# A change to a kernel

A Trainium2 kernel in raw Bass. Each change is traced through the code before it is run; then its result is given, and at the end why.

## The inputs

From the reference program:

~~~python
kernel_name = 'mk_hybrid_d1_jaxref_r8_01a65c'
~~~

The reference program's inputs, by name, type and shape:

~~~text
L0_attn_a_x: float32 [2, 2048, 128]
L0_attn_b_qkv_w: float32 [128, 384]
L0_attn_b_c1: float32 []
L0_attn_b_c2: float32 []
L0_attn_b_conv1_w: float32 [4, 1, 3]
L0_attn_b_gn_g: float32 [4]
L0_attn_b_gn_b: float32 [4]
L0_attn_b_conv2_w: float32 [1, 4, 3]
L0_attn_b_conv2_b: float32 [1]
L0_attn_b_ch_w1: float32 [128, 32]
L0_attn_b_ch_b1: float32 [32]
L0_attn_b_ch_w2: float32 [32, 128]
L0_attn_b_ch_b2: float32 [128]
L0_attn_b_proj_w: float32 [128, 128]
L0_attn_b_proj_b: float32 [128]
L0_ffn_wqkv: float32 [2, 128, 1536]
L0_ffn_q_scale: float32 [2, 64]
L0_ffn_k_scale: float32 [2, 64]
L0_ffn_wo: float32 [2, 512, 128]
L0_ffn_ln_g: float32 [2, 128]
L0_ffn_ln_b: float32 [2, 128]
L0_ffn_w1: float32 [2, 128, 682]
L0_ffn_b1: float32 [2, 682]
L0_ffn_w2: float32 [2, 341, 128]
L0_ffn_b2: float32 [2, 128]
~~~

## The kernel

This version passes the check below. Parts that the changes do not touch are left out, as marked.

~~~python
from collections import namedtuple
from contextlib import ExitStack
import numpy as np
import concourse.bass as bass
from concourse import mybir
F32 = mybir.dt.float32
BF16 = mybir.dt.bfloat16
F32R = mybir.dt.float32r
ALU = mybir.AluOpType
ACT = mybir.ActivationFunctionType
AX = mybir.AxisListType
NB, N, D = 2, 2048, 128
NT = N // 128
# ... lines 14 to 18 left out
NCH = NB * N // CH
# ... lines 20 to 24 left out
NC = 2 * NCH
# ... lines 26 to 28 left out
class Waiter:
# ... lines 30 to 32 left out
    def wait_ge(self, sem, value):
        if value > 0 and self.stood.get(id(sem), 0) < value:
            self.stood[id(sem)] = value
            self.e.wait_ge(sem, value)
def build(nc, a, out):
    ctx = ExitStack()
    with ctx:
        def sb(name, shape, dt=F32):
            return ctx.enter_context(nc.sbuf_tensor(name, shape, dt))
        sem_names = (
            "ld_cst ld_x0 ld_x1 ld_x2 ld_x3 ld_mk ld_small ld_ffw ld_attw ld_w2 s_out "
            "end_pe end_act end_dve end_pool "
            "in_tr in_x c_dve "
            "pl_hi pl_hi_dve pl_lo_dve pl_lo_pool ln_cen ln_sq ln_var ln_ln ln_rs ln_put ln_hi ln_lo "
            "sa_tr sa_tok sa_sc sa_ex sa_hi sa_lo sa_z sa_n sa_pv sa_out "
            "w_hi w_lo w_g w_2h w_2l w_c w_1h w_1l w_bm w_bb "
            "tb_ld tb_sc ys_l sl_hi sl_lo ys_f sf_hi sf_lo "
            "la_pj la_sq la_ss la_rn la_qn la_ta la_tc la_rp la_hi la_hp la_lo la_ht la_lt la_mx la_mr "
# ... lines 51 to 57 stand in the diff
        HL = sb("HL", [128, NB, N], F32R)
        wqh = sb("wqh", [128, 2, 3 * NH * DH], F32R)
        wql = sb("wql", [128, 2, 3 * NH * DH], F32R)
        wo = sb("wo", [128, 2, 4, D])
        w1h = sb("w1h", [128, 2, 2 * HID], F32R)
        w1l = sb("w1l", [128, 2, 2 * HID], F32R)
        w2h = sb("w2h", [114, 2, 3, D], F32R)
        w2l = sb("w2l", [114, 2, 3, D], F32R)
        wb = sb("wb", [128, 3 * D])
        wp = sb("wp", [128, D])
        cw1 = sb("cw1", [128, 32])
        cw2 = sb("cw2", [32, D])
        cst = sb("cst", [128, 7, 128])
        cenr = sb("cenr", [128, 128], F32R)
        mk = sb("mk", [128, 2, 512], BF16)
        eye = sb("eye", [128, 512], BF16)
        idb = sb("idb", [128, 128], BF16)
# ... lines 75 to 79 left out
        ident, cen, avg, sdn, sup, edn, eup = (cst[:, i, :] for i in range(7))
        eps_ap = cstv[:, 0:1]
        PS = ctx.enter_context(nc.psum_tensor("PS", [128, 8, 512], F32))
# ... lines 83 to 88 left out
        with x_scope:
            x1 = x_scope.enter_context(nc.sbuf_tensor("x1", [128, NB, N], F32))
# ... lines 91 to 94 left out
            with ExitStack() as sc:
                BS = Names(ntok=arena(sc, [NT, 128]), nf=[arena(sc, [128]) for _ in range(3)],
# ... lines 97 to 99 left out
            with ExitStack() as sc:
                TT = NB * NT
                BW = Names(st=arena(sc, [5, NB * NT]), dd=[arena(sc, [4, 128]) for _ in range(3)],
# ... lines 103 to 109 left out
            with ExitStack() as sc:
                BO = Names(ob=[arena(sc, [4, 128]) for _ in range(8)])
            with ExitStack() as sc:
                BL = Names(sq=arena(sc, [NH * 2, DH]), qn=arena(sc, [NH * 2, DH]),
# ... lines 114 to 118 left out
                           PT=[arena(sc, [2, 512]) for _ in range(2)], rc=[arena(sc, [2, 4, 1]) for _ in range(2)],
# ... lines 120 to 122 left out
            with ExitStack() as over:
                over.enter_context(nc.sbuf_tensor("under", [128, UNDER], F32))
                with ExitStack() as sc:
                    BR = Names(w1=arena(sc, [2, 2 * HID]), w1g=arena(sc, [2, 2 * HID]))
                with ExitStack() as sc:
                    BV = Names(wce=arena(sc, [258]), wceh=arena(sc, [258], F32R), wcel=arena(sc, [258], F32R))
# ... lines 129 to 131 left out
        def chunk(t, c):
            return t[:, c // 4, (c % 4) * CH:(c % 4 + 1) * CH]
# ... lines 134 to 152 left out
        def pe_end(e):
            e.e.drain().then_inc(S.end_pe, 1)
        def act_end(e):
            e.e.drain().then_inc(S.end_act, 1)
        def dve_end(e):
            e.e.drain().then_inc(S.end_dve, 1)
        def pool_end(e):
            e.e.drain().then_inc(S.end_pool, 1)
        def others_ended(e, stage):
            for s in (S.end_pe, S.end_act, S.end_dve, S.end_pool):
                e.wait_ge(s, stage)
# ... lines 164 to 167 left out
        def load_sp(e):
            xd = a["L0_attn_a_x"].rearrange("b (t p) d -> p (b t) d", p=128)
            e.e.dma_start(cst[:, :, :], a["c_f32"]).then_inc(S.ld_cst, 16)
            for i, s in enumerate((S.ld_x0, S.ld_x1, S.ld_x2, S.ld_x3)):
                e.e.dma_start(B0.xtok[:, 8 * i:8 * i + 8, :], xd[:, 8 * i:8 * i + 8, :]).then_inc(s, 16)
            e.e.dma_start(B0.mkf, a["c_mask"]).then_inc(S.ld_mk, 16)
            for i, n in enumerate(("L0_ffn_q_scale", "L0_ffn_k_scale")):
                e.e.dma_start(qks[:, :, i, :],
                              a[n].rearrange("(o l) d -> o l d", o=1).to_broadcast([128, 2, DH])).then_inc(S.ld_small, 16)
            for dst, src in small:
                e.e.dma_start(dst, src).then_inc(S.ld_small, 16)
            for l in range(2):
                e.e.dma_start(BR.w1[:, l, :], a["L0_ffn_w1"][l]).then_inc(S.ld_ffw, 16)
        def load_pe(e):
            e.wait_ge(S.ld_cst, 16)
            for g in range(8):
                e.wait_ge((S.ld_x0, S.ld_x1, S.ld_x2, S.ld_x3)[g // 2], 16)
                for j in range(4):
                    mm = e.e.transpose(PS[:, g, j * 128:(j + 1) * 128], B0.xtok[:, 4 * g + j, :], ident)
                mm.then_inc(S.in_tr, 1)
            pe_end(e)
        def load_dve(e):
            e.wait_ge(S.ld_cst, 16)
            e.e.tensor_copy(idb[:, :], ident)
# ... lines 192 to 196 left out
            for g in range(8):
                e.wait_ge(S.in_tr, g + 1)
                e.e.tensor_copy(chunk(x1, g), PS[:, g, :])
# ... lines 200 to 205 left out
            dve_end(e)
# ... lines 207 to 210 left out
        def plain_act(e, src, k):
            for c in range(0, NCH, 2):
                e.e.copy(chunk(HH, c), chunk(src, c)).then_inc(S.pl_hi, 1)
        def plain_dve(e, src, k):
            for c in range(1, NCH, 2):
                e.e.tensor_copy(chunk(HH, c), chunk(src, c)).then_inc(S.pl_hi_dve, 1)
                e.wait_ge(S.pl_hi_dve, 4 * k + c // 2 + 1)
                e.e.tensor_tensor(chunk(HL, c), chunk(src, c), chunk(HH, c).bitcast(F32),
                                  ALU.subtract).then_inc(S.pl_lo_dve, 1)
        def plain_pool(e, src, k):
            for c in range(0, NCH, 2):
                e.wait_ge(S.pl_hi, 4 * k + c // 2 + 1)
                e.e.tensor_tensor(chunk(HL, c), chunk(src, c), chunk(HH, c).bitcast(F32),
                                  ALU.subtract).then_inc(S.pl_lo_pool, 1)
        def layernorm_pe(e, k, B, ready, first_bank0=lambda c: None):
            for c in range(NCH + 2):
                if c < NCH:
# ... lines 228 to 232 left out
                    e.e.matmul(PS[:, cen_bank(c), :], cenr[:, :], chunk(HH, c), start=True, stop=False)
                    e.e.matmul(PS[:, cen_bank(c), :], cenr[:, :], chunk(HL, c), start=False,
                               stop=True).then_inc(S.ln_cen, 1)
                if c >= 2:
# ... lines 237 to 240 left out
                    e.e.matmul(PS[:, var_bank(c - 2), :], avg, B.sq[(c - 2) % 3], start=True,
                               stop=True).then_inc(S.ln_var, 1)
        def layernorm_act(e, k, B):
            for c in range(NCH + 2):
                if c < NCH:
# ... lines 246 to 249 left out
                    e.e.activation(B.sq[c % 3], PS[:, cen_bank(c), :], ACT.Square).then_inc(S.ln_sq, 1)
                if 2 <= c < NCH + 2:
# ... lines 252 to 255 left out
                    e.e.activation(B.rs[(c - 2) % 3], PS[:, var_bank(c - 2), :], ACT.Ln, bias=eps_ap).then_inc(S.ln_ln, 1)
                    e.wait_ge(S.ln_ln, n + 1)
                    e.e.activation(B.rs[(c - 2) % 3], B.rs[(c - 2) % 3], ACT.Exp, scale=-0.5).then_inc(S.ln_rs, 1)
        def normed_pe(e, stage, k, j):
            others_ended(e, stage)
# ... lines 261 to 266 left out
            pe_end(e)
        def normed_act(e, stage, k, j, src):
            others_ended(e, stage)
            plain_act(e, src, j)
            layernorm_act(e, k, BN)
            act_end(e)
        def normed_dve(e, stage, k, j, src, twice, more=lambda e: None):
            others_ended(e, stage)
            plain_dve(e, src, j)
            more(e)
            for c in range(NCH):
                e.wait_ge(S.ln_rs, NCH * k + c + 1)
                e.e.tensor_tensor(chunk(yT, c), PS[:, cen_bank(c), :], BN.rs[c % 3], ALU.mult).then_inc(S.ln_put, 1)
                if twice is not None:
                    e.wait_ge(S.ln_put, NCH * k + c + 1)
                    e.e.tensor_copy(chunk(HH, c), chunk(yT, c)).then_inc(S.ln_hi, 1)
            dve_end(e)
        def normed_pool(e, stage, k, j, src, twice):
            others_ended(e, stage)
            plain_pool(e, src, j)
            if twice is not None:
                for c in range(NCH):
                    e.wait_ge(S.ln_hi, NCH * twice + c + 1)
                    e.e.tensor_tensor(chunk(HL, c), chunk(yT, c), chunk(HH, c).bitcast(F32),
                                      ALU.subtract).then_inc(S.ln_lo, 1)
            pool_end(e)
        def self_attention_sp(e, stage):
            others_ended(e, stage)
# ... lines 295 to 305 left out
        def self_attention_pe(e, stage):
            others_ended(e, stage)
            for b in range(NB):
                for g in range(4):
                    e.wait_ge(S.sa_out, 4 * b)
                    for j in range(4):
                        t = 4 * g + j
                        mm = e.e.transpose(PS[:, 4 + g, j * 128:(j + 1) * 128], yT[:, b, t * 128:(t + 1) * 128], ident)
                    mm.then_inc(S.sa_tr, 1)
                for m in range(NT + 2):
                    for h in range(2):
                        if m < NT:
# ... lines 318 to 320 left out
                            for j in range(2):
                                ms = slice(m * 128, (m + 1) * 128)
                                ns = slice((2 * h + j) * 512, (2 * h + j + 1) * 512)
                                mm = halves(e.e, PS[:, 2 * h + j, :], HH[:, b, ms], HL[:, b, ms], HH[:, b, ns], HL[:, b, ns])
                            mm.then_inc(S.sa_sc, 1)
                        if m >= 2:
# ... lines 327 to 332 left out
                            for j in (2 * h, 2 * h + 1):
# ... lines 334 to 337 left out
                                mm = e.e.matmul(o, BS.nl[k], BS.Eh[k][:, js], start=False, stop=(q == NT - 1))
                            if h == 1:
                                mm.then_inc(S.sa_pv, 1)
            pe_end(e)
        def self_attention_act(e, stage):
            others_ended(e, stage)
            for t in range(NTT):
                m = t % NT
                for h in range(2):
# ... lines 347 to 355 left out
                    e.e.copy(BS.Eh[m % 3][:, h * 1024:(h + 1) * 1024], BS.E[h]).then_inc(S.sa_hi, 1)
                if t in (4, 12):
                    l = t // 8
                    e.wait_ge(S.ld_attw, 32 * (l + 1))
                    e.e.copy(wqh[:, l, :], BS.stage).then_inc(S.w_hi, 1)
                if t in (18, 22):
                    l = (t - 16) // 4
                    e.wait_ge(S.ld_w2, 16 * 6)
                    e.e.copy(w2h[:, l, 0:2, :], raw_w2(l)[0:114, 0:2, :])
                    e.e.copy(w2h[0:CW[2], l, 2, :], raw_w2(l)[0:CW[2], 2, :]).then_inc(S.w_2h, 1)
            act_end(e)
        def self_attention_dve(e, stage):
            others_ended(e, stage)
            for b in range(NB):
# ... lines 370 to 396 left out
                for j in range(4):
                    dst = x1[:, b, j * 512:(j + 1) * 512]
                    e.e.tensor_tensor(dst, PS[:, 4 + j, :], dst, ALU.add).then_inc(S.sa_out, 1)
            dve_end(e)
        def self_attention_pool(e, stage):
            others_ended(e, stage)
# ... lines 403 to 415 left out
            pool_end(e)
# ... lines 417 to 434 left out
        def layers_sp(e, stage, u, k):
            others_ended(e, stage - 1)
            hi = lambda i: TS * u + i
            def shifted(ys, C, sem):
                b, n0 = C % NCH // 4, C % 4 * CH
                e.e.dma_start(ys[0:64, :], yT[0:64, b, n0:n0 + CH]).then_inc(sem, 16)
                if n0:
                    e.e.dma_start(ys[64:128, :], yT[64:128, b, n0 - 1:n0 + CH - 1]).then_inc(sem, 16)
                else:
                    e.e.dma_start(ys[64:128, 0:1], cstv[64:128, 2:3]).then_inc(sem, 16)
                    e.e.dma_start(ys[64:128, 1:CH], yT[64:128, b, 0:CH - 1]).then_inc(sem, 16)
            def shift_for_attention(C):
                e.wait_ge(S.sl_lo, NC * u + C)
                if C >= NCH:
                    e.wait_ge(S.ff_out, NC * u + C - NCH + 1)
                shifted(BL.ysl, C, S.ys_l)
            def shift_for_feed_forward(C):
                e.wait_ge(S.ff_nf, NC * u + C)
# ... lines 453 to 472 left out
            def turn(i, part, to, ready, sem):
# ... lines 474 to 477 left out
                e.wait_ge(sem, turned(u, i))
                e.e.dma_start(to[:, :, :, 64 + c0:192 + c0].rearrange("p x c q -> p (x c) q"), part,
                              transpose=True).then_inc(sem, 16)
                if i % RQ == RQ - 1 and i % NT < NT - 1:
                    e.e.dma_start(to[:, 1, :, 0:64], part[64:128, NH * DH:], transpose=True).then_inc(sem, 16)
            tables(0)
            tables(1)
            e.wait_ge(S.ln_put, NCH * k + 1)
            shift_for_attention(0)
            others_ended(e, stage)
            for s in range(STEPS):
                if s + 2 < TS:
                    tables(s + 2)
                if 0 <= s - 2 < TS:
                    turn(s - 2, BL.qh, BL.H, S.la_hi, S.la_ht)
                    turn(s - 2, BL.ql, BL.L, S.la_lo, S.la_lt)
                    own(s - 2)
                if chunk_at(s, -3):
                    shift_for_attention(chunk_at(s, -3))
                if chunk_at(s, 7) is not None:
# ... lines 498 to 503 stand in the diff
            rows = (slice(0, 64), slice(64, 128))
            def first_weights():
                e.wait_ge(S.w_g, 2)
                e.wait_ge(S.ld_small, 16 * (len(small) + 2))
                for l in range(2):
                    for x in range(2):
                        e.e.matmul(PS[:, 4 + 2 * l + x, 0:HID], cen, BR.w1g[:, l, HID * x:HID * x + HID], start=True,
                                   stop=True).then_inc(S.w_c, 1)
                for l in range(2):
                    for i in range(6):
                        s0, wd = HID * (i // 3) + C0[i % 3], CW[i % 3]
                        mm = e.e.matmul(PS[0:wd, 3, 6 * l + i:6 * l + i + 1], BR.w1[:, l, s0:s0 + wd],
                                        vec[:, 2 + l:3 + l], start=True, stop=True)
                mm.then_inc(S.w_bm, 1)
            def project(i):
                l = tile(i)[0]
# ... lines 520 to 523 left out
                for x in range(2):
                    xs = slice(x * 512, (x + 1) * 512)
                    mm = halves(e.e, PS[:, x, :], h, hl, wqh[:, l, xs], wql[:, l, xs])
                mm.then_inc(S.la_pj, 1)
# ... lines 528 to 534 left out
            def maxima(i):
# ... lines 536 to 544 left out
                for c in range(4):
                    for w in range(2):
                        for s in range(2):
                            mm = e.e.matmul(PS[rows[w], 2 + s, 128 * c:128 * c + 128],
# ... lines 549 to 551 left out
                mm.then_inc(S.la_mx, 1)
# ... lines 553 to 573 left out
            def take_off_maxima(i):
                e.wait_ge(S.la_mr, hi(i) + 1)
                for s in range(2):
                    for c in range(4):
                        mm = e.e.matmul(PS[:, 4 + s, 128 * c:128 * c + 128],
                                        BL.mx[i % 2][:, 4 * s + c:4 * s + c + 1].to_broadcast([128, 128]), idb[:, :],
                                        start=False, stop=True, skip_group_check=True)
                mm.then_inc(S.la_s, 1)
            def gather(i):
# ... lines 583 to 589 left out
                for h in range(NH):
                    for w in range(2):
                        V = (BL.vs if w == 0 else BL.va)[i % 2]
                        qs = slice(128 * (h // 2) + 64 * w, 128 * (h // 2) + 64 * w + 64)
                        mm = e.e.matmul(PS[rows[w], 6 + h // 4, 65 * (h % 4):65 * (h % 4) + 65], BL.PT[i % 2][:, h % 2, qs],
                                        V[:, h, :], start=True, stop=True, skip_group_check=True)
                mm.then_inc(S.la_d, 1)
            def turn_result(i):
                e.wait_ge(S.la_ot, hi(i) + 1)
                o = BL.o.rearrange("p b h d -> p (b h d)")
                for j in range(4):
                    mm = e.e.transpose(PS[:, 7, j * 128:(j + 1) * 128], o[:, j * 128:(j + 1) * 128], ident)
                mm.then_inc(S.la_ox, 1)
            def project_out(i):
# ... lines 604 to 609 left out
                for j in range(4):
                    mm = e.e.matmul(PS[:, 5, 0:128], wo[:, l, j, :], BL.ot[:, j, :], start=(j == 0), stop=(j == 3))
                mm.then_inc(S.la_po, 1)
            def fed_banks_free(s):
# ... lines 614 to 617 left out
                if chunk_at(s, 16) is not None:
                    e.wait_ge(S.ff_out, NC * u + chunk_at(s, 16) + 1)
                if chunk_at(s, 13) is not None:
                    e.wait_ge(S.ff_hf, 3 * (NC * u + chunk_at(s, 13)) + 2)
                if chunk_at(s, 14) is not None:
                    e.wait_ge(S.ff_hf, 3 * (NC * u + chunk_at(s, 14)) + 3)
                if chunk_at(s, 10) is not None:
                    e.wait_ge(S.ff_nf, NC * u + chunk_at(s, 10) + 1)
            def first(C, i, x, bank, sem):
# ... lines 627 to 631 left out
                halves(e.e, PS[0:CW[i], bank, :], w1h[:, l, cs], w1l[:, l, cs], fed(HH, C), fed(HL, C)).then_inc(sem, 1)
            def centred(C, bank):
# ... lines 634 to 636 left out
                e.e.matmul(PS[:, bank, :], cenr[:, :], fed(HH, C), start=True, stop=False)
                e.e.matmul(PS[:, bank, :], cenr[:, :], fed(HL, C), start=False, stop=True).then_inc(S.ff_cen, 1)
            def variance(C, bank):
                e.wait_ge(S.ff_sq, NC * u + C + 1)
                e.e.matmul(PS[:, bank, :], avg, BF.sq, start=True, stop=True).then_inc(S.ff_var, 1)
            def second(C, bank):
                l = C // NCH
                e.wait_ge(S.w_2l, 2)
                for i in range(3):
                    e.wait_ge(S.ff_lo, 3 * (NC * u + C) + i + 1)
                    wd = slice(0, CW[i])
                    mm = halves(e.e, PS[:, bank, :], w2h[wd, l, i, :], w2l[wd, l, i, :], hidden(HH, i), hidden(HL, i),
                                more=i > 0, stop=i == 2)
                mm.then_inc(S.ff_m2, 1)
# ... lines 651 to 654 left out
                    first(chunk_at(s, 11), 0, 1, 6, S.ff_g)
                if chunk_at(s, 12) is not None:
                    first(chunk_at(s, 12), 2, 1, 6, S.ff_g)
                if chunk_at(s, 13) is not None:
                    first(chunk_at(s, 13), 0, 0, 6, S.ff_l)
                if chunk_at(s, 10) is not None:
                    variance(chunk_at(s, 10), 6)
            def feed_bank_7(s):
                if chunk_at(s, 9) is not None:
                    centred(chunk_at(s, 9), 5)
                if s >= 4:
                    e.wait_ge(S.la_oe, hi(min(s - 4, TS - 1)) + 1)
                if chunk_at(s, 11) is not None:
                    first(chunk_at(s, 11), 1, 1, 7, S.ff_g)
                if chunk_at(s, 16) is not None:
                    second(chunk_at(s, 16), 7)
                if chunk_at(s, 13) is not None:
# ... lines 672 to 677 stand in the diff
                    scores(s - 3)
                    take_off_maxima(s - 3)
                if on(4):
                    turn_result(s - 4)
                feed_bank_6(s)
                if on(0):
                    project(s)
                if on(2):
                    values(s - 2)
                feed_bank_7(s)
                if u == 0 and s == 0:
                    first_weights()
                late = chunk_at(s, 9) is not None
                if on(4) and not late:
                    project_out(s - 4)
                if on(2):
                    maxima(s - 2)
                if on(4) and late:
                    project_out(s - 4)
                if on(3):
                    gather(s - 3)
            A, B, Z = NC - 3, NC - 2, NC - 1
            last = hi(TS - 1) + 1
            e.wait_ge(S.la_oe, last)
            e.wait_ge(S.la_ot, last)
            e.wait_ge(S.ff_ev, evicted(u, B, 1))
            second(A, 7)
            first(B, 2, 1, 6, S.ff_g)
            first(B, 0, 0, 3, S.ff_l)
            first(B, 1, 0, 2, S.ff_l)
            e.wait_ge(S.la_qn, last)
# ... lines 709 to 728 stand in the diff
                for l in range(2):
                    for x in range(2):
                        e.wait_ge(S.w_c, 2 * l + x + 1)
                        e.e.copy(w1h[:, l, HID * x:HID * x + HID], PS[:, 4 + 2 * l + x, 0:HID]).then_inc(S.w_1h, 1)
            def squares(i):
                e.wait_ge(S.la_ss, hi(i - 1) + 1)
                e.wait_ge(S.la_pj, hi(i) + 1)
                e.e.activation(BL.sq, PS[:, 0:2, :].rearrange("p x (h d) -> p (x h) d", d=DH), ACT.Square).then_inc(S.la_sq, 1)
            def rnorms(i):
                ss = BL.ss[:, i % 2, :]
                e.wait_ge(S.la_ss, hi(i) + 1)
                e.e.activation(ss[:, 16:32], ss[:, 0:16], ACT.Ln, bias=cstv[:, 3:4]).then_inc(S.la_rn, 1)
                e.wait_ge(S.la_rn, 2 * hi(i) + 1)
                e.e.activation(ss[:, 16:32], ss[:, 16:32], ACT.Exp, scale=-0.5).then_inc(S.la_rn, 1)
            def high(i):
                e.wait_ge(S.la_rp, 2 * hi(i) + 2)
                e.wait_ge(S.la_ht, turned(u, i))
                e.wait_ge(S.la_lo, hi(i))
                e.e.copy(BL.qh, BL.ta[i % 2].rearrange("p a b -> p (a b)")).then_inc(S.la_hi, 1)
            def high_there(i):
# ... lines 749 to 751 left out
                e.e.copy(PS[:, 2:4, :].rearrange("p a b -> p (a b)"), BL.qh).then_inc(S.la_hp, 1)
            def copy_values(i):
# ... lines 754 to 758 left out
                e.e.copy(BL.va[i % 2][:, :, 0:DH], PS[:, 4, :].rearrange("p (h d) -> p h d", d=DH)).then_inc(S.la_va, 1)
# ... lines 760 to 764 left out
            def copy_result(i):
                e.wait_ge(S.la_ox, hi(i) + 1)
                e.wait_ge(S.la_po, hi(i))
                e.e.copy(BL.ot.rearrange("p c q -> p (c q)"), PS[:, 7, :]).then_inc(S.la_oe, 1)
            def high_for_attention(C):
# ... lines 770 to 773 left out
                e.e.copy(attended(HH, C), BL.ysl).then_inc(S.sl_hi, 1)
            def high_for_feed_forward(C):
# ... lines 776 to 779 left out
                e.e.copy(fed(HH, C), BL.ysf).then_inc(S.sf_hi, 1)
            def square(C, bank):
# ... lines 782 to 784 left out
                e.e.activation(BF.sq, PS[:, bank, :], ACT.Square).then_inc(S.ff_sq, 1)
            def deviation(C, bank):
                G = NC * u + C
                e.wait_ge(S.ff_var, G + 1)
                e.wait_ge(S.ff_nf, G)
                e.e.activation(PS[:, bank, :], PS[:, bank, :], ACT.Ln, bias=eps_ap).then_inc(S.ff_ln, 1)
                e.wait_ge(S.ff_ln, G + 1)
                e.e.activation(PS[:, bank, :], PS[:, bank, :], ACT.Exp, scale=-0.5).then_inc(S.ff_rs, 1)
            def high_normed(C):
                G = NC * u + C
                e.wait_ge(S.ff_nf, G + 1)
                e.e.copy(fed(HH, C), BF.nf).then_inc(S.nh_hi, 1)
            def gate(C, i, bank):
# ... lines 798 to 800 left out
                e.wait_ge(S.ff_hf, n - 3 + 1)
                e.wait_ge(S.w_bb, 1)
                e.e.activation(BF.gl[i][0:wd, :], PS[0:wd, bank, :], ACT.Identity,
                               bias=b1r[0:wd, l, 3 + i:4 + i]).then_inc(S.ff_ev, 1)
            def gelus(C, some):
                for i in some:
                    e.wait_ge(S.ff_ev, evicted(u, C, i))
                    e.e.activation(BF.gl[i][0:CW[i], :], BF.gl[i][0:CW[i], :], ACT.Gelu).then_inc(S.ff_ge, 1)
            def gelu_there(C, i, bank):
                n = 3 * (NC * u + C) + i
                e.wait_ge(S.ff_g, n + 1)
                e.wait_ge(S.ff_hf, n - 3 + 1)
                e.e.activation(BF.gl[i][0:CW[i], :], PS[0:CW[i], bank, :], ACT.Gelu,
                               bias=b1r[0:CW[i], C // NCH, 3 + i:4 + i]).then_inc(S.ff_ge, 1)
            def high_hidden(C, i):
                n = 3 * (NC * u + C) + i
# ... lines 817 to 822 stand in the diff
                on = lambda lag: 0 <= s - lag < TS
                after_gelus = chunk_at(s, 13) is not None
                if chunk_at(s, 11) is not None:
                    high_normed(chunk_at(s, 11))
                if on(2):
                    high(s - 2)
                if after_gelus and on(4):
                    copy_result(s - 4)
                if on(2):
                    high_there(s - 2)
                if on(3):
                    exps(s - 3)
                if on(4) and not after_gelus:
                    copy_result(s - 4)
                if chunk_at(s, 12) is not None:
                    gate(chunk_at(s, 12), 2, 6)
# ... lines 839 to 851 left out
                if chunk_at(s, 12) is not None:
                    gelus(chunk_at(s, 12), range(3))
                    e.e.preload_act_table_set("natural_log_exp_and_others")
                if on(0):
                    rnorms(s)
                if u == 0 and s == 0:
                    first_weights()
                if chunk_at(s, 13) is not None:
                    high_hidden(chunk_at(s, 13), 0)
                    high_hidden(chunk_at(s, 13), 1)
                if chunk_at(s, 14) is not None:
                    high_hidden(chunk_at(s, 14), 2)
                if chunk_at(s, -2):
                    high_for_attention(chunk_at(s, -2))
            B, Z = NC - 2, NC - 1
            gelus(B, range(2))
            high_for_feed_forward(Z)
            gelu_there(B, 2, 6)
            e.e.preload_act_table_set("natural_log_exp_and_others")
            high_hidden(B, 0)
# ... lines 872 to 886 stand in the diff
            def first_weights():
                for l in range(2):
                    for x in range(2):
                        e.wait_ge(S.w_1h, 2 * l + x + 1)
                        xs = slice(HID * x, HID * x + HID)
                        e.e.tensor_tensor(w1l[:, l, xs], PS[:, 4 + 2 * l + x, 0:HID], w1h[:, l, xs].bitcast(F32),
                                          ALU.subtract).then_inc(S.w_1l, 1)
                e.wait_ge(S.w_bm, 1)
                for l in range(2):
                    for i in range(6):
                        wd, at = CW[i % 3], 6 * l + i
                        o = e.e.tensor_tensor(b1r[0:wd, l, i:i + 1], PS[0:wd, 3, at:at + 1], b1c[0:wd, l, i:i + 1], ALU.add)
                o.then_inc(S.w_bb, 1)
            def norms(i):
                ss = BL.ss[:, i % 2, :]
                e.wait_ge(S.la_sq, hi(i) + 1)
# ... lines 903 to 943 left out
            def add_out(i):
                _, b, t = tile(i)
                dst = yT[:, b, t * 128:(t + 1) * 128]
                e.wait_ge(S.la_po, hi(i) + 1)
                e.e.tensor_tensor(dst, PS[:, 5, 0:128], dst, ALU.add).then_inc(S.la_out, 1)
            def scaled(C, bank):
# ... lines 950 to 952 left out
                e.e.tensor_tensor(BF.nf, PS[:, bank, :], BL.ysf, ALU.mult).then_inc(S.ff_nf, 1)
            def gated(C, i, bank):
# ... lines 955 to 957 left out
                e.wait_ge(S.ff_ge, n + 1)
                e.wait_ge(S.ff_lo, n - 2 + 1)
                e.e.scalar_tensor_tensor(BL.hf[n % 2][0:wd, :], PS[0:wd, bank, :], b1r[0:wd, l, i:i + 1], BF.gl[i][0:wd, :],
                                         ALU.add, ALU.mult).then_inc(S.ff_hf, 1)
            def add_second(C, bank):
                dst, l = chunk(x1 if C >= NCH else yT, C % NCH), C // NCH
# ... lines 964 to 966 left out
                e.e.scalar_tensor_tensor(dst, PS[:, bank, :], vec[:, 4 + l:5 + l], dst, ALU.add, ALU.add).then_inc(S.ff_out, 1)
# ... lines 968 to 985 left out
                if chunk_at(s, 10) is not None:
                    scaled(chunk_at(s, 10), 6)
                if chunk_at(s, 13) is not None:
                    gated(chunk_at(s, 13), 1, 7)
                if chunk_at(s, 14) is not None:
                    gated(chunk_at(s, 14), 2, 7)
                if chunk_at(s, 16) is not None:
                    add_second(chunk_at(s, 16), 7)
                if on(4):
                    add_out(s - 4)
                if u == 0 and s == 0:
                    first_weights()
                if on(2):
                    reduce_maxima(s - 2)
            def low_hidden(C, i):
                n = 3 * (NC * u + C) + i
# ... lines 1002 to 1007 stand in the diff
            e.e.tensor_tensor(fed(HL, Z), BL.ysf, fed(HH, Z).bitcast(F32), ALU.subtract).then_inc(S.sf_lo, 1)
            gated(B, 0, 3)
            gated(B, 1, 2)
            low_hidden(B, 0)
# ... lines 1012 to 1018 stand in the diff
            gated(Z, 0, 5)
            gated(Z, 1, 6)
            low_hidden(Z, 0)
# ... lines 1022 to 1029 stand in the diff
                l = tile(i)[0]
                tb = BL.tb[i % 4].rearrange("p (c x) -> p c x", c=2)
                e.wait_ge(S.tb_ld, 16 * (hi(i) + 1))
                e.e.tensor_tensor(tb, tb, qks[:, l, :, :].rearrange("p a b -> p (a b)")[:, None, :]
                                  .to_broadcast([128, 2, 2 * DH]), ALU.mult).then_inc(S.tb_sc, 1)
            def rope(i):
                g = hi(i)
                e.wait_ge(S.la_qn, g + 1)
                e.wait_ge(S.tb_sc, g + 1)
                e.wait_ge(S.la_rp, 2 * (g - 1) + 2)
                sin = BL.tb[i % 4].rearrange("p (c x o d) -> p c x o d", c=2, x=2, o=1)[:, 1]
                e.e.tensor_tensor(BL.tc.rearrange("p (x h) d -> p x h d", x=2), BL.qn.rearrange("p (x h) d -> p x h d", x=2),
                                  sin.to_broadcast([128, 2, NH, DH]), ALU.mult).then_inc(S.la_tc, 1)
                e.wait_ge(S.la_ta, g + 1)
                e.wait_ge(S.la_tc, g + 1)
                tv = BL.ta[i % 2]
                for s in range(2):
# ... lines 1047 to 1062 left out
            def add_residual(C):
                c = C - NCH
                e.wait_ge(S.la_out, hi(4 * C + 3) + 1)
                e.e.tensor_tensor(chunk(x1, c), chunk(x1, c), chunk(yT, c), ALU.add).then_inc(S.res, 1)
            scale_tables(0)
            low_for_attention(0)
            others_ended(e, stage)
            for s in range(STEPS):
                if chunk_at(s, 11) is not None:
                    low_normed(chunk_at(s, 11))
                if 0 <= s - 1 < TS:
                    rope(s - 1)
                if s + 1 < TS:
                    scale_tables(s + 1)
                if chunk_at(s, 8) is not None:
                    low_for_feed_forward(chunk_at(s, 8))
                if chunk_at(s, -1):
                    low_for_attention(chunk_at(s, -1))
                if chunk_at(s, 13) is not None:
                    low_hidden(chunk_at(s, 13), 0)
                    low_hidden(chunk_at(s, 13), 1)
                if chunk_at(s, 14) is not None:
                    low_hidden(chunk_at(s, 14), 2)
                if chunk_at(s, 12) is not None and chunk_at(s, 12) >= NCH:
# ... lines 1087 to 1093 stand in the diff
            wm = BV.wce[:, 256:258]
            e.e.tensor_reduce(wm, wb2, AX.X, ALU.add).then_inc(S.wv_w, 1)
            e.wait_ge(S.wv_w, 1)
            e.e.tensor_scalar(wm, wm, 1.0 / 128, None, ALU.mult).then_inc(S.wv_w, 1)
            e.wait_ge(S.wv_w, 2)
            e.e.tensor_tensor(BV.wce[:, 0:256].rearrange("p (a b) -> p a b", b=128), wb2,
                              wm.rearrange("p (a o) -> p a o", o=1).to_broadcast([128, 2, 128]),
                              ALU.subtract).then_inc(S.wv_w, 1)
            e.wait_ge(S.wv_w, 3)
            e.e.tensor_copy(BV.wceh, BV.wce).then_inc(S.wv_w, 1)
            e.wait_ge(S.wv_w, 4)
            e.e.tensor_tensor(BV.wcel, BV.wce, BV.wceh.bitcast(F32), ALU.subtract).then_inc(S.wv_w, 1)
        WVC = dict(base=13)
        WVC["ych"] = WVC["base"] + 2
        WVC["mean0"] = WVC["ych"] + 4 + 1
        WVC["mean1"] = WVC["mean0"] + 5
        WVC["var"] = WVC["mean1"] + 2
# ... lines 1111 to 1116 left out
        def weighted_values_pe(e, stage):
            others_ended(e, stage)
# ... lines 1119 to 1121 left out
            def statistics(j):
# ... lines 1123 to 1125 left out
                for s in range(2):
                    h, hl = tokens(HH, 2 * j + s), tokens(HL, 2 * j + s)
                    mm = halves(e.e, PS[:, 2 * (j % 3) + s, 0:258], h, hl, BV.wceh, BV.wcel)
                mm.then_inc(S.wv_p, 1)
            def neighbours(src, nch):
                view = lambda ap: ap.rearrange("p (c b t) -> p c b t", b=NB, t=NT)
                s = view(src)
                for d, (m, ed) in enumerate(((sdn, edn), (sup, eup))):
# ... lines 1134 to 1138 left out
                    mm = e.e.matmul(do, ed, di, start=False, stop=True, skip_group_check=True)
                mm.then_inc(S.wv_nb, 1)
# ... lines 1141 to 1144 left out
            e.e.transpose(PS[:, 0, 0:128], wb[:, 256:384], ident).then_inc(S.wv_v, 1)
# ... lines 1146 to 1156 left out
            for b in range(NB):
                e.wait_ge(S.wv_o, b + 1)
# ... lines 1159 to 1161 left out
            for c in range(NCH):
                e.wait_ge(S.wv_bm, c // 4 + 1)
                e.wait_ge(S.wv_bc, 2)
                if c >= 3:
                    e.wait_ge(S.wv_z, c - 3 + 1)
                halves(e.e, PS[:, c % 3, :], BW.Mh[c // 4], BW.Ml[c // 4], chunk(HH, c), chunk(HL, c)).then_inc(S.wv_x, 1)
            e.wait_ge(S.wv_ex, 1)
            e.wait_ge(S.wv_z, NCH)
            for c in range(NCH):
# ... lines 1171 to 1175 left out
                for j in range(4):
                    t = 4 * c + j
                    mm = e.e.matmul(PS[:, c, 128 * j:128 * j + 128], BW.w[:, 5, t:t + 1].to_broadcast([128, 128]), ident,
                                    start=True, stop=True, skip_group_check=True)
                mm.then_inc(S.wv_bs, 1)
            pe_end(e)
        def weighted_values_act(e, stage):
            others_ended(e, stage)
            sm, w = BW.sm, BW.w
            for j in range(STATS):
# ... lines 1186 to 1188 left out
                e.e.copy(BW.dd[j % 3].rearrange("p (s a) b -> p s (a b)", s=2),
# ... lines 1190 to 1192 left out
            for c in range(NCH):
                e.wait_ge(S.wv_sum, c - 2 + 1)
                e.e.activation(BW.P[c % 2], chunk(yT, c), ACT.Copy, accum_out=BW.ysum[:, c:c + 1]).then_inc(S.wv_sum, 1)
            e.e.preload_act_table_set("sigmoid_and_others")
            e.wait_ge(S.wv_v, 1)
            e.e.copy(BW.wvT, PS[:, 0, 0:128]).then_inc(S.wv_c, 1)
# ... lines 1199 to 1202 left out
            e.e.preload_act_table_set("natural_log_exp_and_others")
            e.wait_ge(S.wv_sg, 2)
            e.wait_ge(S.wv_c, 1)
            for b in range(NB):
                e.e.activation(BW.wpc[b], wp[:, :], ACT.Copy, scale=sm[:, 20 + b:21 + b]).then_inc(S.wv_o, 1)
# ... lines 1208 to 1211 left out
            for b in range(NB):
                e.wait_ge(S.wv_v, 2 + b)
                e.e.copy(BW.Mf[b], PS[:, 1 + b, 0:128]).then_inc(S.wv_c, 1)
                e.wait_ge(S.wv_c, 2 + b)
                e.e.copy(BW.Mh[b], BW.Mf[b]).then_inc(S.wv_bc, 1)
            e.e.preload_act_table_set("sigmoid_and_others")
            for c in range(NCH):
                e.wait_ge(S.wv_x, c + 1)
                e.wait_ge(S.wv_sum, NCH)
                e.e.activation(BW.P[c], PS[:, c % 3, :], ACT.Copy, scale=1.0 / 128).then_inc(S.wv_z, 1)
                if c == 2:
                    e.wait_ge(S.wv_ch, WVC["ode"])
                    e.e.activation(w[:, 4, :], w[:, 3, :], ACT.Sigmoid, bias=vec[:, 44:45]).then_inc(S.wv_sg, 1)
                    e.e.preload_act_table_set("natural_log_exp_and_others")
                    e.wait_ge(S.wv_sg, 3)
                    e.e.activation(w[:, 5, :], w[:, 4, :], ACT.Exp).then_inc(S.wv_ex, 1)
            act_end(e)
        def weighted_values_pool(e, stage):
            others_ended(e, stage)
# ... lines 1231 to 1235 left out
            for c in range(NCH):
                e.e.tensor_tensor(chunk(x1, c), chunk(x1, c), vec[:, 6:7].to_broadcast([128, CH]), ALU.add).then_inc(S.wv_nx, 1)
# ... lines 1238 to 1241 left out
            for c in range(0, NCH, 2):
                e.wait_ge(S.wv_pw, c + 1)
                e.wait_ge(S.wv_nx, c + 1)
                e.e.tensor_tensor(chunk(x1, c), chunk(x1, c), BW.P[c], ALU.add)
            pool_end(e)
        def weighted_values_dve(e, stage):
            others_ended(e, stage)
# ... lines 1249 to 1294 left out
            e.wait_ge(S.wv_sum, NCH)
# ... lines 1296 to 1331 left out
            follow(v.tensor_tensor(w[:, 3, :], w[:, 3, :], w[:, 4, :], ALU.add))
            assert steps[0] == WVC["ode"]
            e.wait_ge(S.wv_ex, 1)
            follow(v.tensor_reduce(sm[:, 22:24], w[:, 5, :].rearrange("p (b t) -> p b t", b=NB), AX.X, ALU.add))
            assert steps[0] == WVC["sums"]
            e.wait_ge(S.wv_gm, 3)
            follow(v.reciprocal(sm[:, 24:26], PS[:, 7, 0:2]))
            assert steps[0] == WVC["end"]
            for c in range(NCH + 1):
                if c < NCH:
                    e.wait_ge(S.wv_bs, c + 1)
                    b = c // 4
                    e.e.scalar_tensor_tensor(BW.P[c], PS[:, c, :], sm[:, 24 + b:25 + b], BW.P[c], ALU.mult,
                                             ALU.mult).then_inc(S.wv_pw, 1)
                if c % 2 == 0 and c:
                    e.wait_ge(S.wv_pw, c)
# ... lines 1348 to 1377 stand in the diff
            load_sp(e)
# ... lines 1379 to 1385 stand in the diff
            normed_pe(e, 1, 0, 0)
            self_attention_pe(e, 2)
            normed_pe(e, 3, 1, 1)
            layers_pe(e, 4, 0)
            normed_pe(e, 5, 2, 2)
# ... lines 1391 to 1397 stand in the diff
            act_end(e)
            normed_act(e, 1, 0, 0, x1)
            self_attention_act(e, 2)
            normed_act(e, 3, 1, 1, x1)
            layers_act(e, 4, 0)
            normed_act(e, 5, 2, 2, x1)
# ... lines 1404 to 1410 stand in the diff
            normed_dve(e, 1, 0, 0, x1, 0)
            self_attention_dve(e, 2)
            normed_dve(e, 3, 1, 1, x1, None)
            layers_dve(e, 4, 0)
            normed_dve(e, 5, 2, 2, x1, 1, value_weights_dve)
# ... lines 1416 to 1422 stand in the diff
            normed_pool(e, 1, 0, 0, x1, 0)
            self_attention_pool(e, 2)
            normed_pool(e, 3, 1, 1, x1, None)
            layers_pool(e, 4, 0)
            normed_pool(e, 5, 2, 2, x1, 1)
            weighted_values_pool(e, 6)
            normed_pool(e, 7, 3, 3, x1, None)
            layers_pool(e, 8, 1)
        block.sync(run_sp)
        block.tensor(run_pe)
        block.vector(run_dve)
        block.scalar(run_act)
        block.gpsimd(run_pool)
def rope_tables():
    f = np.float32
    half = np.arange(0, DH, 2, dtype=f)
# ... lines 1439 to 1447 left out
    S = np.stack([sgn(8 * s * sc), sgn(s / sc)], 1)
# ... lines 1449 to 1452 left out
    I = np.eye(128, dtype=f)
# ... lines 1454 to 1486 left out
~~~

## The check

Each version is built for the chip and then run in the instruction-level simulator with its race detector on. The run must end, and the outputs must be finite and agree with the reference within bounds. A version can fail by a data race, a semaphore race, a deadlock, NaN or inf, wrong values, a read of memory that it has not written, or a refusal by the build. The simulator fills memory that was never written with NaN and refuses most reads of bytes that still belong to an earlier tile.

## Change 1, to the kernel above

~~~diff
--- before.py
+++ after.py
@@ -51,7 +51,7 @@
             "la_v la_va la_own la_past la_s la_e la_d la_rc la_ot la_ox la_oe la_po la_out la_k0 "
             "ff_cen ff_sq ff_var ff_ln ff_rs ff_nf nh_hi nh_lo ff_g ff_ev ff_ge ff_l ff_hf ff_hi ff_lo ff_m2 ff_out "
             "res wv_w wv_p wv_c wv_sq wv_dd wv_mn wv_dm wv_rd wv_sum wv_ch wv_nb wv_gm wv_ga wv_cw wv_sg wv_ex wv_v wv_bc wv_bm "
-            "wv_bs wv_z wv_o wv_x wv_nx wv_pw ou_tr ou_cp").split()
+            "wv_bs wv_z wv_o wv_x wv_nx wv_pw ou_tr ou_ca ou_cp").split()
         S = Names(**{n: ctx.enter_context(nc.semaphore(n)) for n in sem_names})
         yT = sb("yT", [128, NB, N])
         HH = sb("HH", [128, NB, N], F32R)
@@ -498,6 +498,17 @@
                     shift_for_feed_forward(chunk_at(s, 7))
                 if 0 <= s - 2 < TS:
                     past(s - 2)
+            if u == 1:
+                od = out.rearrange("b (t p) d -> p (b t) d", p=128)
+                for g, (sem, n) in enumerate(((S.ou_ca, 1), (S.ou_ca, 2), (S.ou_cp, 1), (S.ou_cp, 2), (S.ou_ca, 3),
+                                              (S.ou_ca, 4), (S.ou_cp, 3))):
+                    e.wait_ge(sem, n)
+                    e.e.dma_start(od[:, 4 * g:4 * g + 4, :], BO.ob[g]).then_inc(S.s_out, 16)
+                e.wait_ge(S.ou_ca, 5)
+                e.e.dma_start(od[:, 28:30, :], BO.ob[7][:, 0:2, :]).then_inc(S.s_out, 16)
+                e.wait_ge(S.ou_cp, 4)
+                e.e.dma_start(od[:, 30:32, :], BO.ob[7][:, 2:4, :]).then_inc(S.s_out, 16)
+                e.wait_ge(S.s_out, 9 * 16)
         def layers_pe(e, stage, u):
             others_ended(e, stage)
             hi = lambda i: TS * u + i
@@ -672,6 +683,10 @@
                     first(chunk_at(s, 13), 1, 0, 7, S.ff_l)
                 if chunk_at(s, 14) is not None:
                     first(chunk_at(s, 14), 2, 0, 7, S.ff_l)
+            def result(g, bank):
+                for j in range(4):
+                    mm = e.e.transpose(PS[:, bank, j * 128:(j + 1) * 128], chunk(x1, g)[:, j * 128:(j + 1) * 128], ident)
+                mm.then_inc(S.ou_tr, 1)
             for s in range(STEPS):
                 on = lambda lag: 0 <= s - lag < TS
                 if on(3):
@@ -709,20 +724,45 @@
             first(B, 2, 0, 0, S.ff_l)
             e.wait_ge(S.la_out, last)
             centred(Z, 5)
+            if u == 1:
+                e.wait_ge(S.ff_out, NC * u + A + 1)
+                result(0, 7)
+                e.wait_ge(S.ff_ge, 3 * (NC * u + B) + 3)
+                result(1, 6)
+                e.wait_ge(S.ff_hf, 3 * (NC * u + B) + 1)
+                result(2, 3)
             e.wait_ge(S.la_e, last)
             second(B, 4)
             variance(Z, 1)
+            if u == 1:
+                e.wait_ge(S.ou_ca, 1)
+                result(3, 7)
+                e.wait_ge(S.ou_ca, 2)
+                result(4, 6)
+                result(5, 5)
+                e.wait_ge(S.ou_cp, 1)
             for i, bank in enumerate((3, 2, 0)):
                 e.wait_ge(S.ff_hf, 3 * (NC * u + B) + i + 1)
                 first(Z, i, 1, bank, S.ff_g)
+            if u == 1:
+                e.wait_ge(S.ou_ca, 4)
             first(Z, 0, 0, 5, S.ff_l)
             e.wait_ge(S.ff_ge, 3 * (NC * u + B) + 3)
             first(Z, 1, 0, 6, S.ff_l)
             e.wait_ge(S.ff_out, NC * u + A + 1)
+            if u == 1:
+                e.wait_ge(S.ou_cp, 2)
             first(Z, 2, 0, 7, S.ff_l)
             e.wait_ge(S.ff_out, NC * u + B + 1)
+            if u == 1:
+                e.wait_ge(S.ff_nf, NC * u + Z + 1)
+                result(6, 1)
             second(Z, 4)
-            pe_end(e)
+            if u == 0:
+                pe_end(e)
+            else:
+                e.wait_ge(S.ff_out, NC * u + Z + 1)
+                result(7, 0)
         def layers_act(e, stage, u):
             hi = lambda i: TS * u + i
             def first_weights():
@@ -817,6 +857,9 @@
                 e.wait_ge(S.ff_hf, n + 1)
                 e.wait_ge(S.ff_m2, NC * u + C)
                 e.e.copy(hidden(HH, i), BL.hf[n % 2][0:CW[i], :]).then_inc(S.ff_hi, 1)
+            def result(g, bank, n=4):
+                e.wait_ge(S.ou_tr, g + 1)
+                e.e.copy(BO.ob[g][:, 0:n, :].rearrange("p a b -> p (a b)"), PS[:, bank, 0:128 * n]).then_inc(S.ou_ca, 1)
             high_for_attention(0)
             others_ended(e, stage)
             for s in range(STEPS):
@@ -872,15 +915,24 @@
             high_hidden(B, 1)
             square(Z, 5)
             high_hidden(B, 2)
+            if u == 1:
+                result(0, 7)
+                result(1, 6)
             deviation(Z, 1)
             e.e.preload_act_table_set("gelu_and_others")
             high_normed(Z)
+            if u == 1:
+                result(4, 6)
+                result(5, 5)
             for i, bank in enumerate((3, 2, 0)):
                 gelu_there(Z, i, bank)
             for i in range(3):
                 high_hidden(Z, i)
-            e.e.preload_act_table_set("natural_log_exp_and_others")
-            act_end(e)
+            if u == 0:
+                e.e.preload_act_table_set("natural_log_exp_and_others")
+                act_end(e)
+            else:
+                result(7, 0, 2)
         def layers_dve(e, stage, u):
             others_ended(e, stage)
             hi = lambda i: TS * u + i
@@ -1002,6 +1054,9 @@
                 e.wait_ge(S.ff_hi, n + 1)
                 e.e.tensor_tensor(hidden(HL, i), BL.hf[n % 2][0:CW[i], :], hidden(HH, i).bitcast(F32),
                                   ALU.subtract).then_inc(S.ff_lo, 1)
+            def result(g, bank, n=0):
+                e.wait_ge(S.ou_tr, g + 1)
+                e.e.tensor_copy(BO.ob[g][:, n:4, :].rearrange("p a b -> p (a b)"), PS[:, bank, 128 * n:512]).then_inc(S.ou_cp, 1)
             A, B, Z = NC - 3, NC - 2, NC - 1
             add_second(A, 7)
             e.wait_ge(S.sf_hi, NC * u + Z + 1)
@@ -1012,7 +1067,11 @@
             gated(B, 2, 0)
             low_hidden(B, 1)
             low_hidden(B, 2)
+            if u == 1:
+                result(2, 3)
             scaled(Z, 1)
+            if u == 1:
+                result(3, 7)
             e.wait_ge(S.nh_hi, NC * u + Z + 1)
             e.e.tensor_tensor(fed(HL, Z), BF.nf, fed(HH, Z).bitcast(F32), ALU.subtract).then_inc(S.nh_lo, 1)
             add_second(B, 4)
@@ -1022,8 +1081,13 @@
             gated(Z, 2, 7)
             low_hidden(Z, 1)
             low_hidden(Z, 2)
+            if u == 1:
+                result(6, 1)
             add_second(Z, 4)
-            dve_end(e)
+            if u == 0:
+                dve_end(e)
+            else:
+                result(7, 0, 2)
         def layers_pool(e, stage, u):
             hi = lambda i: TS * u + i
             def scale_tables(i):
@@ -1087,7 +1151,8 @@
                     add_residual(chunk_at(s, 12))
             add_residual(NC - 2)
             add_residual(NC - 1)
-            pool_end(e)
+            if u == 0:
+                pool_end(e)
         def value_weights_dve(e):
             wb2 = wb[:, 0:256].rearrange("p (a b) -> p a b", b=128)
             e.wait_ge(S.ld_small, 16 * (len(small) + 2))
@@ -1348,30 +1413,6 @@
                     e.wait_ge(S.wv_nx, c)
                     e.e.tensor_tensor(chunk(x1, c - 1), chunk(x1, c - 1), BW.P[c - 1], ALU.add)
             dve_end(e)
-        def result_pe(e, stage):
-            others_ended(e, stage)
-            for g in range(8):
-                for j in range(4):
-                    mm = e.e.transpose(PS[:, g, j * 128:(j + 1) * 128], chunk(x1, g)[:, j * 128:(j + 1) * 128], ident)
-                mm.then_inc(S.ou_tr, 1)
-        def result_copy(e, stage, odd):
-            others_ended(e, stage)
-            for g in range(odd, 8, 2):
-                e.wait_ge(S.ou_tr, g + 1)
-                dst = BO.ob[g].rearrange("p a b -> p (a b)")
-                if odd:
-                    e.e.tensor_copy(dst, PS[:, g, :]).then_inc(S.ou_cp, 1)
-                else:
-                    e.e.copy(dst, PS[:, g, :]).then_inc(S.wv_sum, 1)
-        def result_sp(e):
-            od = out.rearrange("b (t p) d -> p (b t) d", p=128)
-            for g in range(8):
-                if g % 2:
-                    e.wait_ge(S.ou_cp, g // 2 + 1)
-                else:
-                    e.wait_ge(S.wv_sum, NCH + g // 2 + 1)
-                e.e.dma_start(od[:, 4 * g:4 * g + 4, :], BO.ob[g]).then_inc(S.s_out, 16)
-            e.wait_ge(S.s_out, 128)
         block = ctx.enter_context(nc.Block())
         def run_sp(engine):
             e = Waiter(engine)
@@ -1379,7 +1420,6 @@
             self_attention_sp(e, 2)
             layers_sp(e, 4, 0, 1)
             layers_sp(e, 8, 1, 3)
-            result_sp(e)
         def run_pe(engine):
             e = Waiter(engine)
             load_pe(e)
@@ -1391,7 +1431,6 @@
             weighted_values_pe(e, 6)
             normed_pe(e, 7, 3, 3)
             layers_pe(e, 8, 1)
-            result_pe(e, 9)
         def run_act(engine):
             e = Waiter(engine)
             e.e.preload_act_table_set("natural_log_exp_and_others")
@@ -1404,7 +1443,6 @@
             weighted_values_act(e, 6)
             normed_act(e, 7, 3, 3, x1)
             layers_act(e, 8, 1)
-            result_copy(e, 9, 0)
         def run_dve(engine):
             e = Waiter(engine)
             load_dve(e)
@@ -1416,7 +1454,6 @@
             weighted_values_dve(e, 6)
             normed_dve(e, 7, 3, 3, x1, None)
             layers_dve(e, 8, 1)
-            result_copy(e, 9, 1)
         def run_pool(engine):
             e = Waiter(engine)
             pool_end(e)
~~~

### Trace

**1. Hunks in order.**
- Names: adds semaphore `ou_ca`.
- `layers_sp`: for `u == 1`, nine output DMAs from `BO.ob`, with waits on `ou_ca` and `ou_cp`, ending at `s_out` 144.
- `layers_pe`: `result(g, bank)` transposes `x1` chunks into banks 7, 6, 3, 7, 6, 5, 1, 0. New waits; `pe_end` only for `u == 0`.
- `layers_act`: copies of groups 0, 1, 4, 5 and half of 7, counted on `ou_ca`.
- `layers_dve`: copies of groups 2, 3, 6 and the other half of 7, counted on `ou_cp`.
- `layers_pool`: end drain only for `u == 0`.
- `result_pe`, `result_copy`, `result_sp` and their calls are removed, with the stage 9 wait.

**2. Constants.** `chunk` uses c // 4 for the batch and c % 4 within it, so CH = 512 and NCH = 2·2048/512 = 8. NC = 16; A = 13, B = 14, Z = 15. With u = 1, NC·u + A + 1 = 30, B gives 31 and Z gives 32.

**3. Is each `x1` chunk final when transposed?** `add_second` writes `chunk(x1, C % NCH)` for C ≥ 8 and increments `ff_out`. Chunk g is finished at `ff_out` = 16 + 8 + g + 1. For `result(0)` to `result(5)` the wait is 30, which is chunk 5's own count. `result(6,1)` follows the wait for 31, and `result(7,0)` follows the wait for 32. The increments come from one DVE queue on instruction completion. The order of Pool's `add_residual` before `add_second` lies in lines 964 to 966, left out and untouched. With that order kept, the values are final.

**4. Counters against the SP list.** ACT copies 0, 1, 4, 5, 7a, so `ou_ca` runs 1 to 5. DVE copies 2, 3, 6, 7b, so `ou_cp` runs 1 to 4. The SP tuple is (ca1, ca2, cp1, cp2, ca3, ca4, cp3) for groups 0 to 6, then ca5 for tokens 28:30 and cp4 for 30:32. All agree. PE raises `ou_tr` in the order 0 to 7, so `g + 1` names the right group. Nine DMAs share `s_out`, but its only wait is 9·16 = 144, the full total, so no partial count can satisfy it early. The old `wv_sum` counts past NCH have no remaining waiter printed.

**5. Banks 7, 6 and 3.** Bank 7: `second(A, 7)` is read by `add_second(A, 7)`; `ff_out` 30 frees it for `result(0,7)`. `result(3,7)` waits `ou_ca` 1, which is ACT's copy of group 0. `first(Z, 2, 0, 7)` waits `ou_cp` 2, DVE's copy of group 3.

Bank 6: `gelu_there(B, 2, 6)` gives `ff_ge` 3·30+3 = 93; PE waits 93, then `result(1,6)`. `result(4,6)` waits `ou_ca` 2. `first(Z, 1, 0, 6)` stands behind `ou_ca` 4, above the needed 3.

Bank 3: `first(B, 0, 0, 3)` is read by `gated(B, 0, 3)`; PE waits `ff_hf` 91 before `result(2,3)`. Gate `first(Z, 0, 1, 3)` waits `ou_cp` 1.

**6. Banks 5, 1 and 0.** `centred(Z, 5)` is read by `square(Z, 5)`, and `variance(Z, 1)` waits that `ff_sq` count before `result(5,5)` is reached. Reuse by `first(Z, 0, 0, 5)` waits `ou_ca` 4. Bank 1 is last read by `scaled(Z, 1)`; PE waits `ff_nf` 32 before `result(6,1)`. Bank 0 holds `first(Z, 2, 1, 0)`, read by `gelu_there(Z, 2, 0)`. `gated(Z, 2, 7)` waits that `ff_ge`, and `second(Z, 4)` waits the later `ff_lo`, so `result(7,0)` is ordered behind it.

**7. Can the four queues lock?** ACT stops at `result(0,7)` until `ou_tr` 1. Before it come `high_hidden(B, 0..2)` and `square(Z, 5)`; PE issued `centred(Z, 5)` ahead of its new waits, and DVE's `gated(B, ·)` needs only matmuls issued earlier. PE's `ff_hf` 91 comes from `gated(B, 0, 3)`, which precedes every DVE result copy. `second(B, 4)` needs `low_hidden(B, 2)`, which needs `high_hidden(B, 2)`, placed before ACT's first copy. So PE reaches `variance`.

Then `ou_ca` 1 and 2 come, PE issues results 3, 4, 5, and DVE does `result(2,3)`, `scaled(Z, 1)`, `result(3,7)`. `scaled` needs ACT's `deviation`, which stands after `result(1,6)` and needs `variance`. ACT's `high_normed(Z)` needs `ff_nf`, which `scaled` gives; its results 4 and 5 need `ou_tr` 5 and 6, issued before PE waits `ou_cp` 1.

At the end, `result(6,1)` on DVE needs `ou_tr` 7, which PE issues before `second(Z, 4)` and without needing DVE's later work. `add_second(Z, 4)` needs `second(Z, 4)`, and only then does PE wait 32. No cycle.

**8. Does `BO.ob` overlay live bytes?** `BO` and `BL` are opened in sibling scopes, so the 8·2048 = 16384 bytes plausibly cover the start of `BL`. There `sq` and `qn` stand, each 16·64·4 = 4096 bytes: groups 0 and 1 over `sq`, 2 and 3 over `qn`. PE waits `la_out` for the last tile before any result. That count follows `la_po`, `la_oe`, `la_ox`, and behind them the scores, rotation and norms of that tile. `ou_tr` carries this to both copying engines, so the last read of `sq` and the last `qn` read by `rope` are ordered first. What lies from 8 to 16 KiB is in lines 114 to 118, left out; a live `hf` there would matter, but nothing printed puts it there.

**9. Operands and tables.** The transposes keep the fp32 operands and `ident` of the removed code. ACT and DVE read PSUM and write SBUF in fp32. `0:n` and `n:4` with n = 2 give 256 columns on each side: PSUM 0:256 and 256:512. Copy lies in every activation set by the Trainium skill's ScalarE page, so the copies between `Ln`, `Exp` and `Gelu` disturb nothing.

**10. The split of group 7.** ACT `result(7, 0, 2)` and DVE `result(7, 0, 2)` both wait only `ou_tr` 8 and may read bank 0 at once, in disjoint columns. As a data race this has no writer: PE's transposes precede both and nothing rewrites bank 0. The destinations `ob[7][:, 0:2]` and `ob[7][:, 2:4]` are disjoint. The Trainium skill's PSUM page, however, counts two reads by different engines in one bank and quadrant as a collision on the chip. Nothing orders these two reads, so the hazard is real for silicon. Whether the simulator's detector reports two reads is not settled by the printed lines.

**11. Removed end drains.** With stage 9 gone, no printed later wait needs `end_*` beyond stage 8. SP waits all nine DMAs, each behind its copy, and the copies of group 7 follow the full computation.

**12. Forecast.** Values, counts, bank reuse and queue order all close. The riskiest new accesses are the paired reads of bank 0; for data they are closed by `e.wait_ge(S.ou_tr, g + 1)` and the lack of any later writer, but as a bank conflict they remain the one possible failure (B). A pass is the likelier result, with that reservation.

Verdict before the run: it passes the check (chance of passing: 64 in 100).

### Result

The version failed with a data race.

~~~text
PsumBankConflict: PSUM bank conflict (core 0): Activation READ(PS) and the earlier DVE READ(PS) both use PSUM bank 0, partitions 0-31, and nothing orders them: the earlier instruction is DVE instruction #1688 and engine Activation is only synchronized with DVE instructions through #1687.
Prior Instruction I-25568 : DVE TensorCopy wait:S[ou_tr]>=8 out=[dt.float32@t70_set+256:[[512, 128], [1, 256]]] in=[dt.float32@PS_set+256:[[4096, 128], [1, 256]]]  update:S[ou_cp]++1
Current Instruction I-30358 : ACT TensorCopy wait:S[ou_tr]>=8 out=[dt.float32@t70_set:[[512, 128], [1, 256]]] in=[dt.float32@PS_set:[[4096, 128], [1, 256]]]  update:S[ou_ca]++1
~~~

## Trying a fix

Step 10 found this fault. The prior read is DVE instruction #1688, `PS_set+256`; the current one is Activation's `PS_set`. Both wait `ou_tr` 8 only. Separate banks keep the split parallel; bank 4 is free at `ff_out` 32. No other printed group is shared.

~~~diff
--- before.py
+++ after.py
@@ -684,6 +684,7 @@
                 if chunk_at(s, 14) is not None:
                     first(chunk_at(s, 14), 2, 0, 7, S.ff_l)
-            def result(g, bank):
+            def result(g, *banks):
                 for j in range(4):
+                    bank = banks[j * len(banks) // 4]
                     mm = e.e.transpose(PS[:, bank, j * 128:(j + 1) * 128], chunk(x1, g)[:, j * 128:(j + 1) * 128], ident)
                 mm.then_inc(S.ou_tr, 1)
@@ -763,5 +764,5 @@
             else:
                 e.wait_ge(S.ff_out, NC * u + Z + 1)
-                result(7, 0)
+                result(7, 0, 4)
         def layers_act(e, stage, u):
             hi = lambda i: TS * u + i
@@ -1088,5 +1089,5 @@
                 dve_end(e)
             else:
-                result(7, 0, 2)
+                result(7, 4, 2)
         def layers_pool(e, stage, u):
             hi = lambda i: TS * u + i
~~~

ACT reads only bank 0 and DVE only bank 4, columns 256:512, after the fourth transpose raises `ou_tr` to 8. Bank 4's last reader is `add_second(Z, 4)`, whose `ff_out` 32 PE awaits before writing there. Columns, counts and waits stay the same. The remaining risk is a fault hidden behind the last copies, such as the overlay of `BO.ob[7]` on left-out lines; it weighs little, since the run had reached those copies. Chance of passing: 90 in 100.

The patched version passed the check.

The run confirms that with ACT on bank 0 and DVE on bank 4 the check passes; the patched version was not run on a chip. The patch cures the fault, keeps both halves free to overlap and gives up no part of the change. Bank 3 would serve as well: `gelu_there(Z, 0, 3)`, its last reader, precedes `ff_out` 32. A semaphore between the copies would instead end their overlap.

## Why change 1 failed

The deciding rule is in the message and on the Trainium skill's PSUM page: two engines that access one bank and 32-partition quadrant at the same time collide, even if both only read and their columns are disjoint, and here nothing orders the two reads. Before the change, `range(odd, 8, 2)` gave each bank one copying engine.

The hazard holds on a chip too: the page measures ScalarE reads against VectorE reads raising `PSUM_COLLISION` on 20 of 20 executes, mostly with wrong data.

The trace in hindsight. Step 10 found the exact pair and then let it go. "As a data race this has no writer" assumed that what the check calls a data race needs a write. "Whether the simulator's detector reports two reads is not settled by the printed lines" is true of the printed check, which does not name bank conflicts; but the step had already called the hazard real for silicon, and the result counts it as a data race.

Step 12 repeated the error by ranking an unordered same-bank pair as "the one possible failure" beneath a pass, at 64.

The counts recomputed elsewhere hold: 30, 31 and 32 for `ff_out`, 93 for `ff_ge`, 91 for `ff_hf`, 144 for `s_out`, 16384 bytes for `BO.ob`. Step 8's left-out layout raised no fault in the patched version, which keeps the same `BO.ob`. Step 7's "needs only matmuls issued earlier" is too narrow, since `gated` also waits `ff_ge` and `ff_lo`; the gelus of B stand before ACT's first result copy, so its conclusion stands.

To carry over. When a PSUM copy is split between ScalarE and VectorE, check that the two halves lie in different banks or quadrants, or that a semaphore orders them; disjoint columns and the lack of a writer do not make simultaneous reads legal.
